# Graph attention, a KAN spline layer and three graph convolutions

A Trainium2 kernel in raw Bass, and a series of changes to it. Each change is traced through the code, then its result is given.

The kernel runs one hand-written instruction stream per engine and orders the streams with counting semaphores. For each of ten tiles of nodes, DVE and ScalarE build a row of attention weights in the three slots of `EX`, split it into high and low fp16 halves in `HL`, and the sync queue transposes the halves into `AT`. The PE multiplies them with `hH` and `hL` into PSUM banks 4 to 7, counted by `agg_unit`, and ScalarE empties the banks into `AGG`. A spline layer then works in 24 turns: ScalarE and DVE evaluate the basis in scratch that reuses the attention buffers, while the weights in `WKf` are split into fp16 pairs unit by unit under `wk_high` and `wk_low`. Layer normalisation and three graph layers follow.

## The inputs

The reference program's inputs, by name, type and shape:

~~~text
x: float32 [1250, 512]
src: int32 [20000]
dst: int32 [20000]
L0_gnn_W: float32 [512, 512]
L0_gnn_a: float32 [1024, 1]
L0_gnn_base_w: float32 [512, 512]
L0_gnn_spline_w: float32 [512, 512, 8]
L1_gnn_W: float32 [3, 512, 512]
L1_gnn_b: float32 [3, 512]
L1_gnn_gamma: float32 [3, 512]
L1_gnn_beta: float32 [3, 512]
~~~

## The kernel

This version passes the check below. Parts that the changes do not touch are left out, as marked.

~~~python
from contextlib import ExitStack
import concourse.bass as bass
from concourse import mybir
F32 = mybir.dt.float32
F32R = mybir.dt.float32r
F16 = mybir.dt.float16
BF16 = mybir.dt.bfloat16
I32 = mybir.dt.int32
ALU = mybir.AluOpType
ACT = mybir.ActivationFunctionType
AX = mybir.AxisListType.X
P = 128
N = 1250
D = 512
E = 20000
LAYERS = 3
NT = -(-N // P)
NP = NT * P
DC = D // P
NG = 3
G = 418
NGP = NG * G
TAIL = N - (NT - 1) * P
LASTG = N - (NG - 1) * G
STRIP = 4
FINE = 32
KS = 5
WIN = P // FINE
STRIPS = NP // STRIP
THR = STRIPS + 2
VIS = 16
GROUPS = STRIPS // VIS
MOV = NT * STRIP
PER_BANK = VIS // 2
SLOT_SETS = ((0, 4 * VIS), (4 * VIS, STRIPS))
SUB = 16
STEPS = NP // SUB
WIDE = NT * SUB
CHUNKS = KS * P // WIN
EP = CHUNKS * P
NO_NODE = 4096
FAN = 4
BUFS = 3
LOTS = CHUNKS // VIS
SPL = 8
KB = SPL + 1
BLK = DC * D
INV_STEP = 2.5
LEAK = 0.2
BEND = 1 - LEAK
EPS = 1e-5
PAIR = 2
UNITS = KB * DC // PAIR
HALVES = DC // PAIR
TWINS = SPL // 2
TURNS = TWINS * HALVES
RING = 6
EARLY = 2
EXS = 4
YB = 4
SQUARE_BLOCKS = KB
FIRST_TILES = 5
V_STATS = {1: (0, 1), 2: (2,), 5: (5, 6), 6: (7, 8)}
V_DONE = {2: (0, 3), 7: (5, 9)}
S_STATS = {0: 4, 6: 9}
VECTORS_AT = {1: (0, 1), 2: (2, 3)}
VECTORS_OUT, BOUND_AT = 3, 4
BOUND = 1.02
ORDER, ORDER_SUM, ORDER_FLAG = 3, 5, 6
ROOTS_A, ROOTS_B = 2, 8
SCALES_A, SCALES_B = 4, 10
TURN_AT = (5, 6, 8, 9, 11, 12, 14, 15, 16, 17)
COLS = 4
ROW_AT, ST_AT, WA_AT, NORM_AT = 256, 384, 448, 460
ROUND_AT = 2
GROUP_TILES = ((0, 2), (2, 4), (4, 6), (6, 8), (8, 10))
OUT_AFTER = {3: 0, 5: 1, 7: 2}
ROWS_AT = (11, 17)
SCALE_STEP, SQUARES_STEP = 6, 4
WEIGHTS_AT = {7: 0, 8: 1}
AGG_NEEDED = (2, 4, 5)
DEG_AT = 256
SLOTS = 2
ERING = 3
HALF = 2 * P
WEIGHT_SCALE = 4096.0
LATE = 8
LATE_TURN = (0, 1, 1, 2, 2, 3, 3, 4, 5, 6)
XH_FREE = 9
XL_FREE = 14
LN_TILES = ((0, 6), (6, 10))
MEAN_BANKS = (4, 5, 0)
PIECES = [(c, 0, N) for c in range(DC - 1)] + [(DC - 1, g * G, min((g + 1) * G, N)) for g in range(NG)]
VAR_BANKS = (6, 1)
SUM_BANK = (7, 4, 4)
def build(nc, x, xT, src_flat, dst_flat, WT, a_c, wk, gwT, gvec, outT):
    c16_dram = nc.dram_tensor("c16_scratch", (P, NT, NP), F16, kind="Internal").ap()
    dv_dram = nc.dram_tensor("dv_scratch", (NP,), F32, kind="Internal").ap()
    with ExitStack() as ctx:
        def sem(name):
            return ctx.enter_context(nc.semaphore(name))
        base = 16512
        used = {}
        def at(name, col, shape, dt):
            size = 1
            for s in shape:
                size *= s
            size = size * (2 if dt in (F16, BF16) else 4)
            used[name] = (col, col + -(-size // 4))
            return nc.alloc_sbuf_tensor_at(name, [P, *shape], dt, offset=base + 4 * col)
        Z1, Z2, Z3, Z4, Z5 = 0, 12800, 31232, 36352, 50432
        AT = at("AT", Z1, [SLOTS, 2, NT, HALF], F16)
        SHIFTED = at("SHIFTED", Z1 + 5120, [NP], F32)
        OMW = at("OMW", Z1, [2, VIS, WIDE], F16)
# ... lines 115 to 124 left out
        JST = at("JST", Z1 + 4096, [2, D], F16)
        BF = at("BF", Z1 + 4608, [KS, THR], F16)
# ... lines 127 to 130 left out
        XT = at("XT", Z1, [DC, NGP], F32)
        LNS = at("LNS", Z1 + 5024, [NP], F32)
# ... lines 133 to 135 left out
        GWH = at("GWH", Z2, [DC, D], F32R)
        XH = at("XH", Z2 + 2048, [DC, NP], F32R)
        XL = at("XL", Z2 + 7168, [DC, NP], F32R)
        GSQ = at("GSQ", Z2 + 16384, [BLK], F16)
        GSQ1 = at("GSQ1", Z2 + 12288, [BLK], F16)
        GWf = at("GWf", Z4 + 11520, [DC, D], F32)
        GWL = at("GWL", Z2 + 16384, [DC, D], F32R)
        hx = at("hx", Z3, [NT, D], F32)
        EX = at("EX", Z4 + 2560, [ERING, NP], F32)
        MSK = at("MSK", Z4 + 2560, [ERING, 2 * NP], F16)
        HL = at("HL", Z4 + 6400, [2, 2, NP], F16)
        AGG = at("AGG", Z3, [DC, NGP], F32)
        Z = at("Z", Z3, [DC, NGP], F32)
        hH = at("hH", Z4, [NT, D], F16)
        hL = at("hL", Z4 + 11520, [NT, D], F16)
        OR = at("OR", Z4 + 5120, [BUFS, VIS, P], F16)
        OM = at("OM", Z4 + 8192, [BUFS, VIS, MOV], F16)
        jI = at("jI", Z4 + 9160, [STRIPS], I32)
        drise = at("drise", Z4 + 9480, [KS, FINE], F32)
        jrise = at("jrise", Z4 + 9640, [KS, FINE], F32)
        rises = at("rises", Z4 + 9800, [STRIPS], F32)
        rI = at("rI", Z4 + 10120, [STRIPS], I32)
        JSD = at("JSD", Z4 + 8960, [P], F32)
        UC = PAIR * G
        kx = at("kx", Z4 + 3400, [7, UC], F32)
        kr, ka, kb = kx[:, 0:3, :], kx[:, 3:5, :], kx[:, 5:7, :]
        ks2 = [at("ks0", Z1 + 11424, [UC], F32), at("ks1", Z4 + 2560, [UC], F32)]
        kh2 = at("kh", Z4, [2, 2, UC], F16)
        kh = [kh2[:, 0, :, :], kh2[:, 1, :, :]]
        km = at("km", Z4 + 1672, [UC], F16)
        BHL = at("BHL", Z1 + 6400, [RING, 2, PAIR, G], F16)
        sqs = [at("sq0", Z4 + 3400, [DC, G], F32), at("sq1", Z4 + 5072, [DC, G], F32), at("sq2", Z4, [DC, G], F32)]
        lnxs = [at("lnx0", Z4 + 6744, [G], F32), at("lnx1", Z4 + 7168, [G], F32), at("lnx2", Z4 + 1672, [G], F32)]
        lnps = [at("lnp0", Z4 + 7592, [G], F32), at("lnp1", Z4 + 8016, [G], F32), at("lnp2", Z4 + 2096, [G], F32)]
        YH = at("YH", Z4 + 3400, [NT, D], F16)
        YL = at("YL", Z4 + 5960, [NT, D], F16)
        z5 = [Z5]
        def small(name, shape, dt=F32):
            h = at(name, z5[0], shape, dt)
            z5[0] = -(-used[name][1] // 8) * 8
            return h
        ident = small("ident", [P])
# ... lines 178 to 210 left out
        def later_small(name, shape, dt=F32):
            h = at(name, y5[0], shape, dt)
            y5[0] = -(-used[name][1] // 8) * 8
            return h
# ... lines 215 to 227 left out
        LOW = at("LOW", dvb_at, [NP], F32)
# ... lines 229 to 236 left out
        bank = ctx.enter_context(nc.psum_tensor("bank", [P, 8, 512], F32))
# ... lines 238 to 321 left out
        agg_out = sem("agg_out")
        xpad_set = sem("xpad_set")
        sumsq_set = sem("sumsq_set")
        sumsq_done = sem("sumsq_done")
        wscale_set = sem("wscale_set")
        wk_high = sem("wk_high")
        wk_low = sem("wk_low")
        c16_out = sem("c16_out")
        c16_in = sem("c16_in")
        k_far = sem("k_far")
        k_near = sem("k_near")
        k_clip = sem("k_clip")
        k_sq = sem("k_sq")
# ... lines 335 to 367 left out
        def wk_in(i):
            return wk_odd if i % 2 else wk_even
        def wk_count(i):
            return 16 * (i // 2 + 1)
        def each(ap, n):
            return bass.AP(ap.tensor, ap.offset, [ap.ap[0], [0, n], ap.ap[1]])
        def rows_of(row, n):
            return bass.AP(row.tensor, row.offset, [row.ap[0], [0, n], [FAN, row.ap[1][1] // FAN], [1, FAN]])
        def fanned(index, n):
            return bass.AP(index.tensor, index.offset, [index.ap[0], index.ap[1], [0, n // FAN], [1, FAN]])
        def down(col):
            return bass.AP(col.tensor, col.offset, [col.ap[0], [0, P]])
        def fours(onehot):
            return onehot.rearrange("p k (a b) -> p k a b", b=FAN)
        def ex(s):
            return EX[:, s % ERING, :]
        def mask_of(s):
            return MSK[:, s % ERING, 0:NP]
        def place(s):
            return s % (2 * SLOTS), 16 * (s // (2 * SLOTS) + 1)
        def turned(s, part):
            return AT[:, s // 2 % SLOTS, part, :, s % 2 * P:(s % 2 + 1) * P]
        def width_of(i):
            t0, t1 = GROUP_TILES[i]
            return min(t1 * P, NGP) - t0 * P
        def columns_of(i, part, j):
            t0 = GROUP_TILES[i][0]
            return AT[:, t0 // 2 % SLOTS, part, j, t0 % 2 * P:t0 % 2 * P + width_of(i)]
        def sums_of(i, k):
            return bank[:, 4 + k, 0:width_of(i)]
        def pair_done(p):
            return DC * (p + 1)
        flat_bank = bank[:, :, :].rearrange("p b c -> p (b c)")
        trow = flat_bank[:, 0:NP]
        def twin(n):
            return n // TURNS, TWINS - 1 - n % TURNS // HALVES, n % HALVES
        def weights(u):
            return WK0[:, u, :, :] if u < 2 else WKh[:, u - 2, :, :]
        def raw_weights(u):
            return WKf[:, u // 2, u % 2 * (BLK // 2):(u % 2 + 1) * (BLK // 2)]
        def ks(i):
            return ks2[i % 2]
        def silu_item(g, h):
            return g * HALVES + h + (2 * TURNS if g == NG - 1 else 0)
        def turn_item(n):
            return 2 * HALVES + n + (HALVES if n >= 2 * TURNS else 0)
        def silu_unit(g, h):
            return g * HALVES + h + (4 * TURNS if g == NG - 1 else 0)
        def turn_unit(n):
            return 2 * HALVES + 2 * n + (HALVES if n >= 2 * TURNS else 0)
        def wide(ap, m):
            return bass.AP(ap.tensor, ap.offset, [ap.ap[0], ap.ap[1], [0, m]])
        block = ctx.enter_context(nc.Block())
        @block.sync
        def _(sp):
# ... lines 423 to 431 left out
            sp.dma_start(hx[:, FIRST_TILES:NT - 1, :], x[FIRST_TILES * P:(NT - 1) * P, :].rearrange("(t p) d -> p t d", p=P)
                         ).then_inc(x_in, 16)
            sp.dma_start(hx[0:TAIL, NT - 1, :], x[(NT - 1) * P:N, :]).then_inc(x_in, 16)
            for i in range(KB):
                if i >= 2:
                    sp.wait_ge(wk_in(i - 2), wk_count(i - 2))
                sp.dma_start(WKf[:, i, :].rearrange("p (c o) -> p c o", c=DC),
                             wk[i * D:(i + 1) * D, :].rearrange("(c p) o -> p c o", p=P)).then_inc(wk_in(i), 16)
            sp.dma_start(gpar[:, :, :, :], gvec).then_inc(gpar_in, 16)
            for s in range(NT):
                q, _ = place(s)
                if s // 2 >= SLOTS:
                    sp.wait_ge(agg_unit, pair_done(s // 2 - SLOTS))
                sp.wait_ge(att_high, s + 1)
                sp.dma_start(turned(s, 0), HL[:, s % 2, 0, :], transpose=True).then_inc(hi_in[q], 16)
                sp.wait_ge(att_low, s + 1)
                sp.dma_start(turned(s, 1), HL[:, s % 2, 1, :], transpose=True).then_inc(lo_in[q], 16)
                for t in range(2 * s, min(2 * s + 2, NT)):
                    sp.dma_start(c16_dram[:, t, :], C16[:, t, :]).then_inc(c16_out, 16)
            sp.wait_ge(agg_unit, DC * len(GROUP_TILES))
            sp.dma_start(XT[:, :, 0:N], xT.rearrange("(c p) n -> p c n", p=P)).then_inc(xT_in, 16)
            for l in range(LAYERS):
                if l > 0:
                    sp.wait_ge(gw_low, l)
                    sp.wait_ge(gw_squares, l)
                sp.dma_start(GWf[:, :, :], gwT[l].rearrange("(c p) o -> p c o", p=P)).then_inc(gw_in, 16)
                if l == 0:
# ... lines 459 to 464 left out
                    sp.wait_ge(c16_out, 16 * NT)
                    sp.dma_start(C16[:, :, :], c16_dram).then_inc(c16_in, 16)
            for i, (c, n0, n1) in enumerate(PIECES):
                sp.wait_ge(out_set, i + 1)
                sp.dma_start(outT[c * P:(c + 1) * P, n0:n1], Z[:, c, n0:n1]).then_inc(stored, 16)
            sp.wait_ge(stored, 16 * len(PIECES))
        @block.gpsimd
        def _(pool):
            nc.gpsimd.memset(hx[:, NT - 1, :], 0.0).then_inc(pads_set, 1)
            nc.gpsimd.iota(thr[:, :], pattern=[[STRIP, THR]], base=0, channel_multiplier=0,
                           allow_small_or_imprecise_dtypes=True)
# ... lines 476 to 481 left out
            nc.gpsimd.iota(koff[:, :], pattern=[[WIDE, STEPS]], base=0, channel_multiplier=0,
                           allow_small_or_imprecise_dtypes=True).then_inc(consts_set, 1)
            nc.gpsimd.memset(ident[:, :], 0.0)
            pool.drain()
            nc.gpsimd.affine_select(out=ident[:, :], in_=ident[:, :], compare_op=ALU.not_equal, fill=1.0, base=0,
                                    pattern=[[-1, P]], channel_multiplier=1)
            pool.drain()
            nc.gpsimd.tensor_copy(ident16[:, :], ident[:, :]).then_inc(consts_set, 1)
            for t in range(NT):
                pool.wait_ge(h_high, t + 1)
                nc.gpsimd.tensor_tensor(hL[:, t, :], hx[:, t, :], hH[:, t, :], ALU.subtract).then_inc(h_low, 1)
            pool.wait_ge(agg_unit, DC * len(GROUP_TILES))
            nc.gpsimd.memset(XT[:, :, N:NGP], 0.0).then_inc(xpad_set, 1)
            nc.gpsimd.memset(LNS[:, NGP:NP], 0.0).then_inc(xpad_set, 1)
            def split_weights(l):
                pool.wait_ge(gw_high, l + 1)
                nc.gpsimd.tensor_tensor(GWL[:, :, :], GWf[:, :, :], GWH[:, :, :].bitcast(F32), ALU.subtract
                                        ).then_inc(gw_low, 1)
            pool.wait_ge(wk_low, 2 * KB)
            pool.wait_ge(gw_squares, 1)
            split_weights(0)
            pool.wait_ge(k_used, (NG - 1) * UNITS + RING + XH_FREE)
            nc.gpsimd.memset(XH[:, :, N:NP].bitcast(F32), 0.0).then_inc(xpads_zero, 1)
            pool.wait_ge(k_used, (NG - 1) * UNITS + RING + XL_FREE)
            nc.gpsimd.memset(XL[:, :, N:NP].bitcast(F32), 0.0).then_inc(xpads_zero, 1)
            pool.wait_ge(c16_in, 16)
            for t in range(NT):
                d = C16[:, t, t * P:(t + 1) * P]
                nc.gpsimd.tensor_tensor(d, d, ident16[:, :], ALU.add).then_inc(cf_set, 1)
            for l in range(1, LAYERS):
                pool.wait_ge(y_done, NT * l)
                split_weights(l)
        @block.scalar
        def _(act):
# ... lines 516 to 520 left out
            def rows_fanned(i):
                k0, k1 = SLOT_SETS[i]
                act.wait_ge(split_done, i + 1)
                nc.scalar.copy(rwin[:, k0:k1, :], wide(rI[:, k0:k1], FAN)).then_inc(rwin_set, 1)
# ... lines 525 to 548 left out
            def activations(t):
                act.wait_ge(ln_rows, 1 if t < FIRST_TILES else 2)
                nc.scalar.activation(hx[:, t, :], hx[:, t, :], ACT.Relu, bias=lnr[:, 1, t:t + 1],
                                     scale=lnr[:, 0, t:t + 1]).then_inc(h_rows, 1)
            def turned(t):
                act.wait_ge(h_turned, t + 1)
                if t >= 2:
                    act.wait_ge(strow_done, t - 1)
                nc.scalar.copy(hT[:, t % 2, :, :], bank[:, 3, :]).then_inc(h_cols, 1)
# ... lines 558 to 562 left out
            def columns_out():
                act.wait_ge(st_done, NT)
                nc.scalar.copy(st[:, :, :].rearrange("p t k -> p (t k)"), bank[:, 2, ST_AT:ST_AT + NT * COLS]
                               ).then_inc(st_set, 1)
# ... lines 567 to 575 left out
            def vector_bound():
                act.wait_ge(wa_norm, 1)
                nc.scalar.activation(bnd[:, 0:1], bank[:, 2, NORM_AT:NORM_AT + 1], ACT.Sqrt, bias=tiny[:, 0:1],
                                     scale=BOUND * D).then_inc(bound_in, 1)
# ... lines 580 to 616 left out
            def exponential(s):
                act.wait_ge(bent, s + 1)
                act.wait_ge(exp_bias, s + 1)
                nc.scalar.activation(ex(s), ex(s), ACT.Exp, bias=bex[:, s:s + 1]).then_inc(exps, 1)
            def weight_high(s):
                act.wait_ge(inv_set, s + 1)
                if s >= 2:
                    q, full = place(s - 2)
                    act.wait_ge(hi_in[q], full)
                nc.scalar.mul(HL[:, s % 2, 0, :], ex(s), rden[:, s:s + 1]).then_inc(att_high, 1)
            def aggregated(i, k0, k1):
                t0 = GROUP_TILES[i][0] * P
                for k in range(k0, k1):
                    act.wait_ge(agg_unit, DC * i + k + 1)
                    nc.scalar.mul(AGG[:, k, t0:t0 + width_of(i)], sums_of(i, k), 1.0 / WEIGHT_SCALE).then_inc(agg_out, 1)
            def weights_high(u):
                act.wait_ge(wscale_set, 1)
                if u >= 2:
                    act.wait_ge(wk_low, u - 1)
                nc.scalar.mul(weights(u)[:, 0, :], raw_weights(u), wsc[:, 0:1]).then_inc(wk_high, 1)
            exponential(0)
            exponential(1)
            weight_high(0)
            for s in range(1, NT):
                weight_high(s)
                if s + 1 < NT:
                    exponential(s + 1)
                if s - 1 in OUT_AFTER:
                    aggregated(OUT_AFTER[s - 1], 2, DC)
                if s in OUT_AFTER:
                    aggregated(OUT_AFTER[s], 0, 2)
                if s in WEIGHTS_AT:
                    weights_high(WEIGHTS_AT[s])
            nc.scalar.activation(mv[:, 1, 0:1], tiny[:, 0:1], ACT.Silu)
            def agg_half(g, h):
                return AGG[:, PAIR * h:PAIR * h + PAIR, g * G:(g + 1) * G]
            def as_half(ap):
                return ap.rearrange("p (c n) -> p c n", c=PAIR)
            def middle(n):
                g, j, h = twin(n)
                if n >= 3:
                    act.wait_ge(k_cube, n - 2)
                nc.scalar.activation(as_half(kr[:, n % 3, :]), agg_half(g, h), ACT.Abs, bias=cen[:, j:j + 1],
                                     scale=INV_STEP).then_inc(k_far, 1)
            def nearest(n):
                act.wait_ge(k_far, n + 1)
                nc.scalar.activation(kr[:, n % 3, :], kr[:, n % 3, :], ACT.Abs, bias=cen[:, 4:5]).then_inc(k_near, 1)
            def clipped(n):
                act.wait_ge(k_near, n + 1)
                if n >= 2:
                    act.wait_ge(k_cube, n - 1)
                nc.scalar.activation(ka[:, n % 2, :], kr[:, n % 3, :], ACT.Relu, bias=cen[:, 5:6], scale=-1.0)
                nc.scalar.activation(kr[:, n % 3, :], kr[:, n % 3, :], ACT.Relu, bias=cen[:, 6:7], scale=-1.0
                                     ).then_inc(k_clip, 1)
            def scratch_free(i):
                if i >= 2:
                    act.wait_ge(k_low, i - 1)
            def squares_of(n, i):
                act.wait_ge(k_clip, n + 1)
                scratch_free(i)
                nc.scalar.activation(ks(i)[:, :], ka[:, n % 2, :], ACT.Square, scale=(1.0 / 6.0) ** 0.5)
                if n >= 2:
                    act.wait_ge(k_val, n - 1)
                nc.scalar.activation(kb[:, n % 2, :], kr[:, n % 3, :], ACT.Square, scale=(4.0 / 6.0) ** 0.5
                                     ).then_inc(k_sq, 1)
            def silu_of(g, h):
                act.wait_ge(agg_out, DC * AGG_NEEDED[g])
                scratch_free(silu_item(g, h))
                nc.scalar.activation(as_half(ks(silu_item(g, h))[:, :]), agg_half(g, h), ACT.Silu).then_inc(k_silu, 1)
            def silu_high(g, h):
                act.wait_ge(k_silu, g * HALVES + h + 1)
                act.wait_ge(k_used, silu_unit(g, h) + 1)
                nc.scalar.copy(BHL[:, silu_unit(g, h) % RING, 0, :, :], as_half(ks(silu_item(g, h))[:, :])
                               ).then_inc(k_high, 1)
            def turn_high(n):
                act.wait_ge(k_val, n + 1)
                if n >= 2:
                    act.wait_ge(k_lower, n - 1)
                nc.scalar.copy(kh[n % 2][:, 0, :], ks(turn_item(n))[:, :]).then_inc(k_high, 1)
            act.wait_ge(c16_out, 16 * NT)
            silu_of(0, 0)
            act.wait_ge(att_low, NT)
            silu_of(0, 1)
            silu_high(0, 0)
            silu_high(0, 1)
            aggregated(3, 0, DC)
            weights_high(2)
            weights_high(3)
            silu_of(1, 0)
            silu_of(1, 1)
            silu_high(1, 0)
            silu_high(1, 1)
            weights_high(4)
            weights_high(5)
            for s in (NT - 2, NT - 1):
                q, full = place(s)
                act.wait_ge(hi_in[q], full)
                act.wait_ge(lo_in[q], full)
            middle(0)
            nearest(0)
            clipped(0)
            squares_of(0, turn_item(0))
            aggregated(4, 0, DC)
            weights_high(6)
            weights_high(7)
            turn_high(0)
            middle(1)
            nearest(1)
            clipped(1)
            middle(2)
            nearest(2)
            for u in range(LATE, 2 * KB):
                if LATE_TURN[u - LATE] == 0:
                    weights_high(u)
            for n in range(1, NG * TURNS):
                i = turn_item(n)
                if n == 2 * TURNS:
                    silu_of(2, 0)
                    turn_high(n - 1)
                    silu_of(2, 1)
                    silu_high(2, 0)
                squares_of(n, i)
                if n + 1 < NG * TURNS:
                    clipped(n + 1)
                if n + 2 < NG * TURNS:
                    middle(n + 2)
                if n == 2 * TURNS:
                    silu_high(2, 1)
                elif n >= 2:
# ... lines 746 to 752 left out
            def gw_squared(l, out):
                act.wait_ge(gw_in, 16 * (l + 1))
                nc.scalar.activation(out[:, :], GWf[:, :, :].rearrange("p c o -> p (c o)"), ACT.Square,
                                     accum_out=gsx[:, l, 0:1]).then_inc(gw_squares, 1)
            def width(g):
                return min((g + 1) * G, N) - g * G
            def high_part(g):
                act.wait_ge(ln_dev, g + 1)
                y = slice(g * G, g * G + width(g))
                nc.scalar.activation(XH[:, :, y], AGG[:, :, y], ACT.Relu).then_inc(x_high, 1)
            def squared(g):
                act.wait_ge(ln_dev, g + 1)
                nc.scalar.activation(sqs[g][:, :, :], AGG[:, :, g * G:(g + 1) * G], ACT.Square).then_inc(ln_sqr, 1)
            def deviations(i):
                t = slice(*LN_TILES[i])
# ... lines 768 to 770 left out
            def feature_high(l, t):
                act.wait_ge(y_done, l * NT + (t + 1))
                if l == 0:
                    act.wait_ge(ln_inv, 1 if t < LN_TILES[0][1] else 2)
                else:
                    act.wait_ge(gw_scale, l + 1)
                nc.scalar.mul(YH[:, t, :], bank[:, YB + t % YB, :], dvl[:, l, t:t + 1]).then_inc(y_high, 1)
            act.wait_ge(deg_read, 1)
            nc.scalar.activation(dvc[:, :], dvc[:, :], ACT.Sqrt, bias=1.0).then_inc(degs_out, 1)
# ... lines 780 to 820 left out
        def _(dve):
            V = nc.vector
# ... lines 823 to 837 left out
            def flat2(ap):
                return ap.rearrange("p a b -> p (a b)")
# ... lines 840 to 863 left out
            def stationary(buf, index):
                V.tensor_tensor(fours(OR[:, buf, :, :]), rows_of(iota[:, 0:P], VIS), fanned(index, P), ALU.is_equal)
            def moving(buf, index, ready):
                V.tensor_tensor(fours(OM[:, buf, :, :]), rows_of(iota[:, 0:MOV], VIS), fanned(index, MOV), ALU.is_equal
                                ).then_inc(ready, 1)
            def moving_wide(buf, index, ready):
                V.tensor_tensor(fours(OMW[:, buf, :, :]), rows_of(iota[:, :], VIS), fanned(index, WIDE), ALU.is_equal
                                ).then_inc(ready, 1)
            def row_sums(t):
# ... lines 873 to 876 left out
                V.bn_stats(bnx[:, t, :], hx[:, t, :])
            def row_moments(t0, t1):
                dve.drain()
                for t in range(t0, t1):
                    ins = V.bn_aggr(mvx[:, t, :], bnx[:, t, :])
                ins.then_inc(x_stats, 1)
            def row_scales(i, t0, t1, t2):
                dve.wait_ge(ln_rowstd, i + 1)
                V.reciprocal(lnr[:, 0, t0:t2], lnr[:, 0, t0:t2])
                dve.drain()
                V.scalar_tensor_tensor(lnr[:, 1, t0:t1], mvx[:, t0:t1, 0:1].rearrange("p t k -> p (t k)"), -1.0,
                                       lnr[:, 0, t0:t1], ALU.mult, ALU.mult)
                V.tensor_tensor(lnr[:, 1, t1:t2], mv[:, 1, t1:t2], lnr[:, 0, t1:t2], ALU.mult).then_inc(ln_rows, 1)
            def block_squares():
                dve.wait_ge(sq_done, 1)
                V.tensor_tensor_reduce(out=JSD[:, :], in0=ident[:, :], in1=bank[:, 3, 0:P], scale=1.0, scalar=0.0,
                                       op0=ALU.mult, op1=ALU.add, accum_out=wss[:, 0:1]).then_inc(sq_read, 1)
            def order_check():
                V.tensor_tensor(drise[:, :, :], dT[:, :, 1:FINE + 1], dT[:, :, 0:FINE], ALU.subtract)
# ... lines 896 to 901 left out
            def order_flag():
                dve.wait_ge(rises_done, 1)
                V.tensor_tensor(flag[0:1, 2:3], bank[0:1, 0, 0:1], flag[0:1, 1:2], ALU.add)
                dve.drain()
                V.tensor_copy(ctl[0:1, :], flag[0:1, 2:3]).then_inc(ctl_set, 1)
            def rounded(t):
                dve.wait_ge(h_rows, t + 1)
                V.tensor_copy(hH[:, t, :], hx[:, t, :]).then_inc(h_high, 1)
            def bounds():
                dve.wait_ge(bound_in, 1)
                V.tensor_scalar(bnd[:, 1:2], bnd[:, 0:1], LEAK, None, ALU.mult).then_inc(bound_set, 1)
            split(0)
            for n in range(GROUPS):
                if n >= BUFS:
                    dve.wait_ge(sub_counted, n - BUFS + 1)
                if n in (0, 4):
                    dve.wait_ge(rwin_set, 1 if n == 0 else 2)
                    dve.wait_ge(kwin_set, 1 if n == 0 else 2)
                stationary(n % BUFS, rwin[:, n * VIS:(n + 1) * VIS, :])
                moving(n % BUFS, kwin[:, n * VIS:(n + 1) * VIS, :], onehots)
# ... lines 922 to 942 left out
            with dve.If(bad > 0):
# ... lines 944 to 967 left out
                                  ).then_inc(g_copied, 1)
                dve.wait_ge(g_copied, 1 + STEPS)
            V.memset(junk[:, 0:1], 0.0).then_inc(counts_final, 1)
            def largest(s):
                if s >= ERING:
                    dve.wait_ge(att_low, s - ERING + 1)
                V.tensor_scalar(mask_of(s), C16[:, s, :], 1.0, None, ALU.min).then_inc(mask_set, 1)
                dve.wait_ge(rows_copied, 3)
                dve.wait_ge(mask_set, s + 1)
                V.tensor_tensor_reduce(out=mask_of(s), in0=mask_of(s), in1=SHIFTED[:, :], scale=1.0, scalar=0.0,
                                       op0=ALU.mult, op1=ALU.max, accum_out=mx[:, 0, s:s + 1]).then_inc(masked, 1)
            def bias_column(s):
                t = slice(s, s + 1)
# ... lines 981 to 983 left out
                dve.drain()
                V.tensor_tensor(bex[:, t], mx[:, 1, t], mx[:, 2, t], ALU.min).then_inc(exp_bias, 1)
            def bent_row(s):
                dve.wait_ge(masked, s + 1)
                V.scalar_tensor_tensor(ex(s), trow, st[:, s, 2:3], LOW[:, :], ALU.add, ALU.max).then_inc(bent, 1)
# ... lines 989 to 996 left out
            def attention_low(s):
                dve.wait_ge(att_high, s + 1)
                if s >= 2:
                    q, full = place(s - 2)
                    dve.wait_ge(lo_in[q], full)
                V.scalar_tensor_tensor(HL[:, s % 2, 1, :], ex(s), rden[:, s:s + 1], HL[:, s % 2, 0, :], ALU.mult, ALU.subtract
                                       ).then_inc(att_low, 1)
            dve.wait_ge(sub_counted, GROUPS)
            dve.wait_ge(sub_copied, GROUPS)
            dve.wait_ge(st_done, NT)
            dve.wait_ge(st_set, 1)
            def weight_scale():
                dve.wait_ge(sumsq_done, 1)
                V.tensor_scalar(wsc[:, 1:2], bank[:, 3, 0:1], 1e-30, None, ALU.add)
                dve.drain()
                V.tensor_scalar(wsi[:, 0:1], wsc[:, 1:2].bitcast(I32), 23, None, ALU.arith_shift_right)
                dve.drain()
                V.tensor_scalar(wsi[:, 1:2], wsi[:, 0:1], 125, None, ALU.subtract)
                dve.drain()
                V.tensor_scalar(wsi[:, 0:1], wsi[:, 1:2], 1, None, ALU.arith_shift_right)
                dve.drain()
                V.tensor_scalar(wsi[:, 1:2], wsi[:, 0:1], -1, 141, ALU.mult, ALU.add)
                dve.drain()
                V.tensor_scalar(wsc[:, 0:1].bitcast(I32), wsi[:, 1:2], 23, None, ALU.arith_shift_left).then_inc(wscale_set, 1)
                dve.wait_ge(wscale_set, 1)
                V.reciprocal(wsc[:, 1:2], wsc[:, 0:1])
            def weights_low(m):
                dve.wait_ge(wk_high, m + 1)
                V.scalar_tensor_tensor(weights(m)[:, 1, :], raw_weights(m), wsc[:, 0:1], weights(m)[:, 0, :],
                                       ALU.mult, ALU.subtract).then_inc(wk_low, 1)
            def flat(ap):
                return ap.rearrange("p c n -> p (c n)")
            def cube_outer(n, i):
                dve.wait_ge(k_sq, n + 1)
                V.tensor_tensor(ks(i)[:, :], ka[:, n % 2, :], ks(i)[:, :], ALU.mult)
            def cube_inner(n):
                V.tensor_tensor(kb[:, n % 2, :], kr[:, n % 3, :], kb[:, n % 2, :], ALU.mult).then_inc(k_cube, 1)
            def spline(n, i):
                dve.wait_ge(k_cube, n + 1)
                V.tensor_tensor(ks(i)[:, :], ks(i)[:, :], kb[:, n % 2, :], ALU.subtract).then_inc(k_val, 1)
            def above(n):
                g, j, h = twin(n)
                dve.wait_ge(agg_out, DC * AGG_NEEDED[g])
                V.tensor_scalar(km[:, :].rearrange("p (c n) -> p c n", c=PAIR),
                                AGG[:, PAIR * h:PAIR * h + PAIR, g * G:(g + 1) * G], (j - 1.5) / INV_STEP, None,
                                ALU.is_ge).then_inc(k_mask, 1)
            def silu_low(g, h):
                i = silu_item(g, h)
                dve.wait_ge(k_high, i + 1)
                slot = BHL[:, silu_unit(g, h) % RING, :, :, :]
                V.tensor_tensor(flat(slot[:, 1, :, :]), ks(i)[:, :], flat(slot[:, 0, :, :]), ALU.subtract).then_inc(k_low, 1)
            def turn_low(n):
                i = turn_item(n)
                dve.wait_ge(k_high, i + 1)
                V.tensor_tensor(kh[n % 2][:, 1, :], ks(i)[:, :], kh[n % 2][:, 0, :], ALU.subtract).then_inc(k_low, 1)
            def both(u):
                return BHL[:, u % RING, :, :, :].rearrange("p i c n -> p i (c n)")
            def upper(n):
                u = turn_unit(n)
                dve.wait_ge(k_low, turn_item(n) + 1)
                dve.wait_ge(k_mask, n + 1)
                dve.wait_ge(k_used, u + 1)
                mask = bass.AP(km[:, :].tensor, km[:, :].offset, [km[:, :].ap[0], [0, 2], km[:, :].ap[1]])
                V.tensor_tensor(both(u), kh[n % 2], mask, ALU.mult).then_inc(k_upper, 1)
            def lower(n):
                u = turn_unit(n)
                dve.wait_ge(k_upper, n + 1)
                dve.wait_ge(k_used, u + 2)
                V.tensor_tensor(both(u + 1), kh[n % 2], both(u), ALU.subtract).then_inc(k_lower, 1)
            def copied(g):
                dve.wait_ge(k_used, g * UNITS + (UNITS + RING))
# ... lines 1068 to 1086 left out
            for s in range(2, NT):
# ... lines 1088 to 1094 left out
                if s == SQUARES_STEP:
                    block_squares()
                    dve.wait_ge(degs_done, 1)
                    V.tensor_copy(dvc[:, :], bank[:, 3, DEG_AT:DEG_AT + NT]).then_inc(deg_read, 1)
                    dve.wait_ge(sq_read, 1)
                    V.tensor_copy(wsc[:, 0:1], wss[:, 0:1]).then_inc(sumsq_set, 1)
                if s == SCALE_STEP:
                    weight_scale()
            weights_low(0)
            weights_low(1)
            silu_low(0, 0)
            silu_low(0, 1)
            weights_low(2)
            weights_low(3)
            silu_low(1, 0)
            silu_low(1, 1)
            weights_low(4)
            weights_low(5)
            cube_outer(0, turn_item(0))
            cube_inner(0)
            spline(0, turn_item(0))
            dve.wait_ge(agg_unit, DC * len(GROUP_TILES))
            weights_low(6)
            weights_low(7)
            above(0)
            turn_low(0)
            upper(0)
            lower(0)
            for u in range(LATE, 2 * KB):
                if LATE_TURN[u - LATE] == 0:
                    weights_low(u)
            def input_bounds():
                dve.wait_ge(gpar_in, 16)
                V.memset(gsx[:, 0, 1:2], 2.0)
                for l in range(1, LAYERS):
                    for k in range(2):
                        q = gpar[:, 1 + k, l, :]
                        V.tensor_tensor_reduce(out=gxj[:, l - 1, k, :], in0=q, in1=q, scale=1.0, scalar=0.0, op0=ALU.mult,
                                               op1=ALU.add, accum_out=gxw[:, l - 1, k:k + 1])
                dve.drain()
                for l in range(1, LAYERS):
                    ins = V.scalar_tensor_tensor(gsx[:, l, 1:2], gxw[:, l - 1, 0:1], float(NGP), gxw[:, l - 1, 1:2],
                                                 ALU.mult, ALU.add)
                ins.then_inc(gx_set, 1)
            for n in range(1, NG * TURNS):
                i = turn_item(n)
                fresh = n in (1, 2 * TURNS)
                if n == 2 * TURNS:
                    above(n - 1)
                    turn_low(n - 1)
                    upper(n - 1)
                    lower(n - 1)
                    silu_low(2, 0)
                if n >= TURNS and n % TURNS == TURNS // 2:
                    copied(n // TURNS - 1)
                if n == TURNS + 2:
                    input_bounds()
                cube_outer(n, i)
                if not fresh:
                    above(n - 1)
                    turn_low(n - 1)
                elif n > 1:
                    silu_low(2, 1)
                cube_inner(n)
                if not fresh:
                    upper(n - 1)
                spline(n, i)
                if not fresh:
# ... lines 1163 to 1175 left out
            def added(g):
                chunk_sum(lnxs[g][:, :], XT[:, :, g * G:(g + 1) * G], lnps[g], ln_added)
# ... lines 1178 to 1183 left out
            def squares_added(g):
                dve.wait_ge(ln_sqr, g + 1)
                dve.drain()
                chunk_sum(LNS[:, g * G:(g + 1) * G], sqs[g], lnps[g], ln_sqadded)
# ... lines 1188 to 1218 left out
            def feature_low(l, t):
                dve.wait_ge(y_high, l * NT + (t + 1))
                V.scalar_tensor_tensor(YL[:, t, :], bank[:, YB + t % YB, :], dvl[:, l, t:t + 1], YH[:, t, :],
                                       ALU.mult, ALU.subtract).then_inc(y_low, 1)
# ... lines 1223 to 1294 left out
        def _(pe):
# ... lines 1296 to 1330 left out
            def block_squares(i):
                pe.wait_ge(wk_in(i), wk_count(i))
                top = WKf[:, i, :].bitcast(BF16).rearrange("p (n k) -> p n k", k=2)[:, :, 1]
                for q in range(BLK // P):
                    part = top[:, q * P:(q + 1) * P]
                    ins = mm(bank[:, 3, 0:P], part, part, start=(i == 0 and q == 0),
                             stop=(i == SQUARE_BLOCKS - 1 and q == BLK // P - 1))
                if i == SQUARE_BLOCKS - 1:
                    ins.then_inc(sq_done, 1)
            def vector_norm():
                pe.wait_ge(wa_squared, 1)
                mm(bank[:, 2, NORM_AT:NORM_AT + 1], ones[:, :], wsum[:, 0:1], start=True, stop=True).then_inc(wa_norm, 1)
# ... lines 1343 to 1392 left out
            with pe.If(bad > 0):
# ... lines 1394 to 1399 left out
                with pe.Fori(0, STEPS) as n:
                    pe.wait_ge(g_copied, n + 1)
                    mm(window, later[0:1, :], iota[0:1, :], start=True, stop=False)
                    with pe.Fori(0, LOTS // 2) as q:
                        for i in range(2):
# ... lines 1405 to 1407 left out
                            ins.then_inc(g_onehots_used, 1)
                    mm(window, later[0:1, :], iota[0:1, :], start=False, stop=True).then_inc(g_counted, 1)
                pe.wait_ge(g_copied, 1 + STEPS)
            pe.wait_ge(sub_copied, GROUPS)
            pe.wait_ge(consts_set, 2)
            def degrees():
                for t in range(NT):
                    for s in range(NT):
                        ins = mm(bank[:, 3, DEG_AT + t:DEG_AT + t + 1], C16[:, s, t * P:(t + 1) * P], ones16[:, 0:1],
                                 start=(s == 0), stop=(s == NT - 1))
                ins.then_inc(degs_done, 1)
            degrees()
            for i in range(SQUARE_BLOCKS):
                block_squares(i)
            def attend(i, k):
                out = sums_of(i, k)
                t0, t1 = GROUP_TILES[i]
                for s in range(t0, t1):
                    q, full = place(s)
                    pe.wait_ge(hi_in[q], full)
                for j in range(NT):
                    for lhs in (hH, hL):
                        mm(out, lhs[:, j, k * P:(k + 1) * P], columns_of(i, 0, j), start=(j == 0 and lhs is hH), stop=False)
                for s in range(t0, t1):
                    q, full = place(s)
                    pe.wait_ge(lo_in[q], full)
                for j in range(NT):
                    ins = mm(out, hH[:, j, k * P:(k + 1) * P], columns_of(i, 1, j), start=False, stop=(j == NT - 1))
                ins.then_inc(agg_unit, 1)
            pe.wait_ge(h_low, NT)
            for i, (t0, t1) in enumerate(GROUP_TILES):
                for k in range(DC):
                    if i >= 1:
                        pe.wait_ge(agg_out, DC * (i - 1) + k + 1)
                    attend(i, k)
                if i == 1:
                    pe.wait_ge(sumsq_set, 1)
                    mm(bank[:, 3, 0:1], ones[:, :], wsc[:, 0:1], start=True, stop=True).then_inc(sumsq_done, 1)
            def means(g):
                pe.wait_ge(ln_added, g + 1)
                mm(bank[:, MEAN_BANKS[g], 0:G], ones[:, :], lnxs[g][:, :], start=True, stop=True).then_inc(ln_sum, 1)
            def variances(i):
                pe.wait_ge(ln_sqadded, i + 2)
# ... lines 1451 to 1455 left out
            def weight_norm(l):
                pe.wait_ge(gw_squares, l + 1)
                pe.wait_ge(gx_set, 1)
                mm(bank[:, SUM_BANK[l], 0:2], ones[:, :], gsx[:, l, :], start=True, stop=True).then_inc(gw_sums, 1)
            def unit(g, u, v):
                for o in range(DC):
# ... lines 1462 to 1469 left out
            def silu_units(g):
                for h in range(HALVES):
                    pe.wait_ge(k_low, silu_item(g, h) + 1)
                    unit(g, h, silu_unit(g, h))
            pe.wait_ge(masked, NT)
            pe.wait_ge(bent, NT)
            pe.wait_ge(wscale_set, 1)
            pe.wait_ge(wk_low, HALVES)
            silu_units(0)
            pe.wait_ge(agg_out, DC * len(GROUP_TILES))
            silu_units(1)
            for g in range(NG):
# ... lines 1482 to 1553 left out
_ORDER = ["x", "xT", "src_flat", "dst_flat", "WT", "a_c", "wk", "gwT", "gvec"]
def kernel(**inputs):
# ... lines 1556 to 1580 left out
    aps = [nc.dram_tensor(f"in_{k}", arrays[k].shape, mybir.dt.from_np(arrays[k].dtype), kind="ExternalInput").ap()
           for k in _ORDER]
    out = nc.dram_tensor("outT", (D, N), F32, kind="ExternalOutput").ap()
# ... lines 1584 to 1587 left out
~~~

## The check

Each version is built for the chip and then run in the instruction-level simulator with its race detector on. The run must end, and the outputs must be finite and agree with the reference within bounds. A version can fail by a data race (a PSUM bank conflict among them), a semaphore race, a deadlock, NaN or inf, wrong values, a read of memory that it has not written, or a refusal by the build. The simulator fills memory that was never written with NaN and refuses most reads of bytes that still belong to an earlier tile.

## Change 1, to the kernel above

This one passes the check and is taken as given; a later change starts from it.

~~~diff
--- before.py
+++ after.py
@@ -77,7 +77,6 @@
 OUT_AFTER = {3: 0, 5: 1, 7: 2}
 ROWS_AT = (11, 17)
 SCALE_STEP, SQUARES_STEP = 6, 4
-WEIGHTS_AT = {7: 0, 8: 1}
 AGG_NEEDED = (2, 4, 5)
 DEG_AT = 256
 SLOTS = 2
@@ -325,6 +324,7 @@
         sumsq_done = sem("sumsq_done")
         wscale_set = sem("wscale_set")
         wk_high = sem("wk_high")
+        wk_early = sem("wk_early")
         wk_low = sem("wk_low")
         c16_out = sem("c16_out")
         c16_in = sem("c16_in")
@@ -490,6 +490,11 @@
             for t in range(NT):
                 pool.wait_ge(h_high, t + 1)
                 nc.gpsimd.tensor_tensor(hL[:, t, :], hx[:, t, :], hH[:, t, :], ALU.subtract).then_inc(h_low, 1)
+            pool.wait_ge(wscale_set, 1)
+            for u in range(LATE):
+                if u >= 2:
+                    pool.wait_ge(wk_low, u - 1)
+                nc.gpsimd.tensor_scalar(weights(u)[:, 0, :], raw_weights(u), wsc[:, 0:1], None, ALU.mult).then_inc(wk_early, 1)
             pool.wait_ge(agg_unit, DC * len(GROUP_TILES))
             nc.gpsimd.memset(XT[:, :, N:NGP], 0.0).then_inc(xpad_set, 1)
             nc.gpsimd.memset(LNS[:, NGP:NP], 0.0).then_inc(xpad_set, 1)
@@ -645,8 +650,6 @@
                     aggregated(OUT_AFTER[s - 1], 2, DC)
                 if s in OUT_AFTER:
                     aggregated(OUT_AFTER[s], 0, 2)
-                if s in WEIGHTS_AT:
-                    weights_high(WEIGHTS_AT[s])
             nc.scalar.activation(mv[:, 1, 0:1], tiny[:, 0:1], ACT.Silu)
             def agg_half(g, h):
                 return AGG[:, PAIR * h:PAIR * h + PAIR, g * G:(g + 1) * G]
@@ -700,14 +703,10 @@
             silu_high(0, 0)
             silu_high(0, 1)
             aggregated(3, 0, DC)
-            weights_high(2)
-            weights_high(3)
             silu_of(1, 0)
             silu_of(1, 1)
             silu_high(1, 0)
             silu_high(1, 1)
-            weights_high(4)
-            weights_high(5)
             for s in (NT - 2, NT - 1):
                 q, full = place(s)
                 act.wait_ge(hi_in[q], full)
@@ -717,8 +716,6 @@
             clipped(0)
             squares_of(0, turn_item(0))
             aggregated(4, 0, DC)
-            weights_high(6)
-            weights_high(7)
             turn_high(0)
             middle(1)
             nearest(1)
@@ -1021,7 +1018,10 @@
                 dve.wait_ge(wscale_set, 1)
                 V.reciprocal(wsc[:, 1:2], wsc[:, 0:1])
             def weights_low(m):
-                dve.wait_ge(wk_high, m + 1)
+                if m < LATE:
+                    dve.wait_ge(wk_early, m + 1)
+                else:
+                    dve.wait_ge(wk_high, m + 1 - LATE)
                 V.scalar_tensor_tensor(weights(m)[:, 1, :], raw_weights(m), wsc[:, 0:1], weights(m)[:, 0, :],
                                        ALU.mult, ALU.subtract).then_inc(wk_low, 1)
             def flat(ap):
@@ -1100,29 +1100,14 @@
                     V.tensor_copy(wsc[:, 0:1], wss[:, 0:1]).then_inc(sumsq_set, 1)
                 if s == SCALE_STEP:
                     weight_scale()
-            weights_low(0)
-            weights_low(1)
             silu_low(0, 0)
             silu_low(0, 1)
-            weights_low(2)
-            weights_low(3)
+            for u in range(4):
+                weights_low(u)
             silu_low(1, 0)
             silu_low(1, 1)
-            weights_low(4)
-            weights_low(5)
-            cube_outer(0, turn_item(0))
-            cube_inner(0)
-            spline(0, turn_item(0))
-            dve.wait_ge(agg_unit, DC * len(GROUP_TILES))
-            weights_low(6)
-            weights_low(7)
-            above(0)
-            turn_low(0)
-            upper(0)
-            lower(0)
-            for u in range(LATE, 2 * KB):
-                if LATE_TURN[u - LATE] == 0:
-                    weights_low(u)
+            for u in range(4, LATE):
+                weights_low(u)
             def input_bounds():
                 dve.wait_ge(gpar_in, 16)
                 V.memset(gsx[:, 0, 1:2], 2.0)
@@ -1136,9 +1121,9 @@
                     ins = V.scalar_tensor_tensor(gsx[:, l, 1:2], gxw[:, l - 1, 0:1], float(NGP), gxw[:, l - 1, 1:2],
                                                  ALU.mult, ALU.add)
                 ins.then_inc(gx_set, 1)
-            for n in range(1, NG * TURNS):
+            for n in range(NG * TURNS):
                 i = turn_item(n)
-                fresh = n in (1, 2 * TURNS)
+                fresh = n in (0, 2 * TURNS)
                 if n == 2 * TURNS:
                     above(n - 1)
                     turn_low(n - 1)
~~~

## Change 2, to the kernel above

This one passes the check and is taken as given; some later changes start from it.

~~~diff
--- before.py
+++ after.py
@@ -76,6 +76,8 @@
 GROUP_TILES = ((0, 2), (2, 4), (4, 6), (6, 8), (8, 10))
 OUT_AFTER = {3: 0, 5: 1, 7: 2}
 ROWS_AT = (11, 17)
+OWN_MASKS = 2
+HIGH_FIRST = (0, 1, 2, 3, 4)
 SCALE_STEP, SQUARES_STEP = 6, 4
 WEIGHTS_AT = {7: 0, 8: 1}
 AGG_NEEDED = (2, 4, 5)
@@ -446,7 +448,7 @@
                 sp.dma_start(turned(s, 0), HL[:, s % 2, 0, :], transpose=True).then_inc(hi_in[q], 16)
                 sp.wait_ge(att_low, s + 1)
                 sp.dma_start(turned(s, 1), HL[:, s % 2, 1, :], transpose=True).then_inc(lo_in[q], 16)
-                for t in range(2 * s, min(2 * s + 2, NT)):
+                for t in range(2 * s - 2, 2 * s) if 1 <= s <= NT // 2 else ():
                     sp.dma_start(c16_dram[:, t, :], C16[:, t, :]).then_inc(c16_out, 16)
             sp.wait_ge(agg_unit, DC * len(GROUP_TILES))
             sp.dma_start(XT[:, :, 0:N], xT.rearrange("(c p) n -> p c n", p=P)).then_inc(xT_in, 16)
@@ -487,9 +489,6 @@
                                     pattern=[[-1, P]], channel_multiplier=1)
             pool.drain()
             nc.gpsimd.tensor_copy(ident16[:, :], ident[:, :]).then_inc(consts_set, 1)
-            for t in range(NT):
-                pool.wait_ge(h_high, t + 1)
-                nc.gpsimd.tensor_tensor(hL[:, t, :], hx[:, t, :], hH[:, t, :], ALU.subtract).then_inc(h_low, 1)
             pool.wait_ge(agg_unit, DC * len(GROUP_TILES))
             nc.gpsimd.memset(XT[:, :, N:NGP], 0.0).then_inc(xpad_set, 1)
             nc.gpsimd.memset(LNS[:, NGP:NP], 0.0).then_inc(xpad_set, 1)
@@ -634,11 +633,21 @@
                 if u >= 2:
                     act.wait_ge(wk_low, u - 1)
                 nc.scalar.mul(weights(u)[:, 0, :], raw_weights(u), wsc[:, 0:1]).then_inc(wk_high, 1)
+            def mask(s):
+                act.wait_ge(counts_final, 1)
+                act.wait_ge(mask_set, s)
+                if s >= ERING:
+                    act.wait_ge(att_low, s - ERING + 1)
+                nc.scalar.activation(mask_of(s), C16[:, s, :], ACT.Sign).then_inc(mask_set, 1)
             exponential(0)
             exponential(1)
             weight_high(0)
             for s in range(1, NT):
                 weight_high(s)
+                if s == 1:
+                    mask(2)
+                if s + 2 < NT:
+                    mask(s + 2)
                 if s + 1 < NT:
                     exponential(s + 1)
                 if s - 1 in OUT_AFTER:
@@ -907,6 +916,8 @@
             def rounded(t):
                 dve.wait_ge(h_rows, t + 1)
                 V.tensor_copy(hH[:, t, :], hx[:, t, :]).then_inc(h_high, 1)
+                dve.wait_ge(h_high, t + 1)
+                V.tensor_tensor(hL[:, t, :], hx[:, t, :], hH[:, t, :], ALU.subtract).then_inc(h_low, 1)
             def bounds():
                 dve.wait_ge(bound_in, 1)
                 V.tensor_scalar(bnd[:, 1:2], bnd[:, 0:1], LEAK, None, ALU.mult).then_inc(bound_set, 1)
@@ -971,7 +982,8 @@
             def largest(s):
                 if s >= ERING:
                     dve.wait_ge(att_low, s - ERING + 1)
-                V.tensor_scalar(mask_of(s), C16[:, s, :], 1.0, None, ALU.min).then_inc(mask_set, 1)
+                if s < OWN_MASKS:
+                    V.tensor_scalar(mask_of(s), C16[:, s, :], 1.0, None, ALU.min).then_inc(mask_set, 1)
                 dve.wait_ge(rows_copied, 3)
                 dve.wait_ge(mask_set, s + 1)
                 V.tensor_tensor_reduce(out=mask_of(s), in0=mask_of(s), in1=SHIFTED[:, :], scale=1.0, scalar=0.0,
@@ -1419,7 +1431,7 @@
             degrees()
             for i in range(SQUARE_BLOCKS):
                 block_squares(i)
-            def attend(i, k):
+            def attend_high(i, k):
                 out = sums_of(i, k)
                 t0, t1 = GROUP_TILES[i]
                 for s in range(t0, t1):
@@ -1428,6 +1440,9 @@
                 for j in range(NT):
                     for lhs in (hH, hL):
                         mm(out, lhs[:, j, k * P:(k + 1) * P], columns_of(i, 0, j), start=(j == 0 and lhs is hH), stop=False)
+            def attend_low(i, k):
+                out = sums_of(i, k)
+                t0, t1 = GROUP_TILES[i]
                 for s in range(t0, t1):
                     q, full = place(s)
                     pe.wait_ge(lo_in[q], full)
@@ -1439,7 +1454,12 @@
                 for k in range(DC):
                     if i >= 1:
                         pe.wait_ge(agg_out, DC * (i - 1) + k + 1)
-                    attend(i, k)
+                    attend_high(i, k)
+                    if i not in HIGH_FIRST:
+                        attend_low(i, k)
+                if i in HIGH_FIRST:
+                    for k in range(DC):
+                        attend_low(i, k)
                 if i == 1:
                     pe.wait_ge(sumsq_set, 1)
                     mm(bank[:, 3, 0:1], ones[:, :], wsc[:, 0:1], start=True, stop=True).then_inc(sumsq_done, 1)
~~~

## Change 3, on top of change 1

~~~diff
--- before.py
+++ after.py
@@ -77,6 +77,7 @@
 OUT_AFTER = {3: 0, 5: 1, 7: 2}
 ROWS_AT = (11, 17)
 SCALE_STEP, SQUARES_STEP = 6, 4
+WEIGHTS_AT = {7: 0, 8: 1}
 AGG_NEEDED = (2, 4, 5)
 DEG_AT = 256
 SLOTS = 2
@@ -324,7 +325,6 @@
         sumsq_done = sem("sumsq_done")
         wscale_set = sem("wscale_set")
         wk_high = sem("wk_high")
-        wk_early = sem("wk_early")
         wk_low = sem("wk_low")
         c16_out = sem("c16_out")
         c16_in = sem("c16_in")
@@ -490,11 +490,6 @@
             for t in range(NT):
                 pool.wait_ge(h_high, t + 1)
                 nc.gpsimd.tensor_tensor(hL[:, t, :], hx[:, t, :], hH[:, t, :], ALU.subtract).then_inc(h_low, 1)
-            pool.wait_ge(wscale_set, 1)
-            for u in range(LATE):
-                if u >= 2:
-                    pool.wait_ge(wk_low, u - 1)
-                nc.gpsimd.tensor_scalar(weights(u)[:, 0, :], raw_weights(u), wsc[:, 0:1], None, ALU.mult).then_inc(wk_early, 1)
             pool.wait_ge(agg_unit, DC * len(GROUP_TILES))
             nc.gpsimd.memset(XT[:, :, N:NGP], 0.0).then_inc(xpad_set, 1)
             nc.gpsimd.memset(LNS[:, NGP:NP], 0.0).then_inc(xpad_set, 1)
@@ -650,6 +645,8 @@
                     aggregated(OUT_AFTER[s - 1], 2, DC)
                 if s in OUT_AFTER:
                     aggregated(OUT_AFTER[s], 0, 2)
+                if s in WEIGHTS_AT:
+                    weights_high(WEIGHTS_AT[s])
             nc.scalar.activation(mv[:, 1, 0:1], tiny[:, 0:1], ACT.Silu)
             def agg_half(g, h):
                 return AGG[:, PAIR * h:PAIR * h + PAIR, g * G:(g + 1) * G]
@@ -703,10 +700,14 @@
             silu_high(0, 0)
             silu_high(0, 1)
             aggregated(3, 0, DC)
+            weights_high(2)
+            weights_high(3)
             silu_of(1, 0)
             silu_of(1, 1)
             silu_high(1, 0)
             silu_high(1, 1)
+            weights_high(4)
+            weights_high(5)
             for s in (NT - 2, NT - 1):
                 q, full = place(s)
                 act.wait_ge(hi_in[q], full)
@@ -716,6 +717,8 @@
             clipped(0)
             squares_of(0, turn_item(0))
             aggregated(4, 0, DC)
+            weights_high(6)
+            weights_high(7)
             turn_high(0)
             middle(1)
             nearest(1)
@@ -1018,10 +1021,7 @@
                 dve.wait_ge(wscale_set, 1)
                 V.reciprocal(wsc[:, 1:2], wsc[:, 0:1])
             def weights_low(m):
-                if m < LATE:
-                    dve.wait_ge(wk_early, m + 1)
-                else:
-                    dve.wait_ge(wk_high, m + 1 - LATE)
+                dve.wait_ge(wk_high, m + 1)
                 V.scalar_tensor_tensor(weights(m)[:, 1, :], raw_weights(m), wsc[:, 0:1], weights(m)[:, 0, :],
                                        ALU.mult, ALU.subtract).then_inc(wk_low, 1)
             def flat(ap):
~~~

The change returns the first LATE weight units from GpSimd to ScalarE under `wk_high`, and keeps the DVE order of the version before it. Two things are to be checked: whether the `wk_high` and `wk_low` waits of `weights_high` and `weights_low` can all be met in the two engines' orders, and whether `above(0)` writes `km` only after the PE's last read of `hH`.

ScalarE raises `wk_high` to 2 in steps 7 and 8 of its tile loop, and its `silu_high(0, 0)` and `silu_high(0, 1)` wait on no weight. DVE's two `silu_low(0, h)` therefore pass, and `weights_low(0)` and `weights_low(1)` bring `wk_low` to 2. `weights_high(2)` and `weights_high(3)` need 1 and 2, and DVE answers with 3 and 4. After the `silu_high(1, h)` pair, units 4 and 5 need 3 and 4, and units 6 and 7 need 5 and 6. Between units 5 and 6 ScalarE asks DVE only for `k_low` 3, in `squares_of(0, turn_item(0))`, which `silu_low(1, 0)` has given. `turn_high(0)`, the first to need `spline(0)`, stands behind unit 7, so no circle closes.

`km` lies at Z4 + 1672, inside the 2560 words of `hH`. DVE calls `above(0)` at n = 1, after `cube_outer(1)` has waited for `k_sq` 2. The first increment precedes `aggregated(4, 0, DC)`, but the second, from `squares_of(1)`, follows it, and it has waited for `agg_unit` 20, set by the last matmul of the last attend.

Verdict: it passes the check.

Result: the version passed the check.

## Change 4, on top of change 2

This one passes the check and is taken as given; a later change starts from it.

~~~diff
--- before.py
+++ after.py
@@ -440,14 +440,22 @@
                 sp.dma_start(WKf[:, i, :].rearrange("p (c o) -> p c o", c=DC),
                              wk[i * D:(i + 1) * D, :].rearrange("(c p) o -> p c o", p=P)).then_inc(wk_in(i), 16)
             sp.dma_start(gpar[:, :, :, :], gvec).then_inc(gpar_in, 16)
-            for s in range(NT):
-                q, _ = place(s)
+            def turn_high(s):
+                sp.wait_ge(att_high, s + 1)
+                sp.dma_start(turned(s, 0), HL[:, s % 2, 0, :], transpose=True).then_inc(hi_in[place(s)[0]], 16)
+            def turn_low(s):
+                sp.wait_ge(att_low, s + 1)
+                sp.dma_start(turned(s, 1), HL[:, s % 2, 1, :], transpose=True).then_inc(lo_in[place(s)[0]], 16)
+            turn_high(0)
+            turn_high(1)
+            turn_low(0)
+            turn_low(1)
+            for s in range(1, NT):
                 if s // 2 >= SLOTS:
                     sp.wait_ge(agg_unit, pair_done(s // 2 - SLOTS))
-                sp.wait_ge(att_high, s + 1)
-                sp.dma_start(turned(s, 0), HL[:, s % 2, 0, :], transpose=True).then_inc(hi_in[q], 16)
-                sp.wait_ge(att_low, s + 1)
-                sp.dma_start(turned(s, 1), HL[:, s % 2, 1, :], transpose=True).then_inc(lo_in[q], 16)
+                if s > 1:
+                    turn_high(s)
+                    turn_low(s)
                 for t in range(2 * s - 2, 2 * s) if 1 <= s <= NT // 2 else ():
                     sp.dma_start(c16_dram[:, t, :], C16[:, t, :]).then_inc(c16_out, 16)
             sp.wait_ge(agg_unit, DC * len(GROUP_TILES))
~~~

## Change 5, on top of change 4

~~~diff
--- before.py
+++ after.py
@@ -649,6 +649,7 @@
                 nc.scalar.activation(mask_of(s), C16[:, s, :], ACT.Sign).then_inc(mask_set, 1)
             exponential(0)
             exponential(1)
+            mask(2)
             weight_high(0)
             for s in range(1, NT):
                 weight_high(s)
~~~

The change adds a call of `mask(2)` on ScalarE between `exponential(1)` and `weight_high(0)`. Two things are to be checked: whether every `mask_set` count waited for by `mask` and `largest` stands for the masks written up to that step, and whether nothing on ScalarE writes `mask_of(2)` once `largest(2)` has started on it, other than `exponential(2)`.

DVE writes masks 0 and 1 itself, since `OWN_MASKS` is 2, and brings `mask_set` to 2. ScalarE now calls `mask(2)` twice: the new call, and the old one under `if s == 1:`. Each waits for `mask_set` 2 and adds 1, giving 3 and 4. `largest(3)` asks for 4, so that count is reached before `mask(3)` has written anything.

Both calls write `mask_of(2)`, slot 2 of `MSK`. Between them stand `weight_high(0)` and `weight_high(1)`, which wait for `inv_set` 1 and 2. In the version it starts from, the only `mask(2)` came after `weight_high(1)`, so DVE must raise `inv_set` to 2 before `largest(2)` passes its wait for 3, and DVE is unchanged. The second call's own `mask_set` 2 is met by DVE's masks alone. No wait on ScalarE up to the second call needs the first call's increment, so the two writes of the slot are unordered: a data race at the second call.

A strict FIFO engine would leave equal bytes there. `largest(2)`, released at 3, also works in place with no order against the rewrite of the slot; the unordered pair of writes needs no DVE progress past `inv_set` 2, so it stands whether or not `largest(2)` has begun.

Verdict: it fails with a data race.

Result: the version failed with a data race.

~~~text
RaceCondition: Single-core race (core 0)
WRITE(MSK_82) without proper synchronization with prior op WRITE(MSK_82) which is Activation instruction #83, but this WRITE is only synchronized with Activation instructions through #82.
Prior Instruction I-509 : ACT Activation wait:S[mask_set]>=2 out=[dt.float16@MSK_82_set+5120:[[7680, 128], [1, 1280]]] in=[dt.float16@C16_52_set+2560:[[12800, 128], [1, 1280]], 0, 1, 0] func=ActivationFunctionType.Sign  update:S[mask_set]++1
Current Instruction I-516 : ACT Activation wait:S[mask_set]>=2 out=[dt.float16@MSK_82_set+5120:[[7680, 128], [1, 1280]]] in=[dt.float16@C16_52_set+2560:[[12800, 128], [1, 1280]], 0, 1, 0] func=ActivationFunctionType.Sign  update:S[mask_set]++1
~~~

## Change 6, on top of change 2

~~~diff
--- before.py
+++ after.py
@@ -77,7 +77,6 @@
 OUT_AFTER = {3: 0, 5: 1, 7: 2}
 ROWS_AT = (11, 17)
 OWN_MASKS = 2
-HIGH_FIRST = (0, 1, 2, 3, 4)
 SCALE_STEP, SQUARES_STEP = 6, 4
 WEIGHTS_AT = {7: 0, 8: 1}
 AGG_NEEDED = (2, 4, 5)
@@ -641,11 +640,10 @@
                 nc.scalar.activation(mask_of(s), C16[:, s, :], ACT.Sign).then_inc(mask_set, 1)
             exponential(0)
             exponential(1)
+            mask(2)
             weight_high(0)
             for s in range(1, NT):
                 weight_high(s)
-                if s == 1:
-                    mask(2)
                 if s + 2 < NT:
                     mask(s + 2)
                 if s + 1 < NT:
@@ -1431,7 +1429,7 @@
             degrees()
             for i in range(SQUARE_BLOCKS):
                 block_squares(i)
-            def attend_high(i, k):
+            def attend(i, k):
                 out = sums_of(i, k)
                 t0, t1 = GROUP_TILES[i]
                 for s in range(t0, t1):
@@ -1440,9 +1438,6 @@
                 for j in range(NT):
                     for lhs in (hH, hL):
                         mm(out, lhs[:, j, k * P:(k + 1) * P], columns_of(i, 0, j), start=(j == 0 and lhs is hH), stop=False)
-            def attend_low(i, k):
-                out = sums_of(i, k)
-                t0, t1 = GROUP_TILES[i]
                 for s in range(t0, t1):
                     q, full = place(s)
                     pe.wait_ge(lo_in[q], full)
@@ -1454,12 +1449,7 @@
                 for k in range(DC):
                     if i >= 1:
                         pe.wait_ge(agg_out, DC * (i - 1) + k + 1)
-                    attend_high(i, k)
-                    if i not in HIGH_FIRST:
-                        attend_low(i, k)
-                if i in HIGH_FIRST:
-                    for k in range(DC):
-                        attend_low(i, k)
+                    attend(i, k)
                 if i == 1:
                     pe.wait_ge(sumsq_set, 1)
                     mm(bank[:, 3, 0:1], ones[:, :], wsc[:, 0:1], start=True, stop=True).then_inc(sumsq_done, 1)
~~~

The change moves ScalarE's `mask(2)` ahead of `weight_high(0)` and merges `attend_high` and `attend_low` back into one `attend` per chunk. Two things are to be checked: whether the waits of `mask(2)` can be met before `weight_high(0)` runs, with the `MSK` slot free, and whether `agg_unit` counts from `attend` still match what `aggregated` and the reuse of `AT` wait for.

`mask(2)` waits for `counts_final` 1 and `mask_set` 2; 2 is below `ERING`, so it asks no `att_low`. Just ahead of it ScalarE runs `exponential(1)`, which waits for `bent` 2. DVE gives that in `bent_row(1)`, behind `masked` 2, hence behind `largest(1)`, whose reduction has waited for `mask_set` 2; `counts_final` is earlier in DVE's order. Both waits are already met, with `weight_high(0)` still to come. `mask_of(2)` is slot 2 of three, while `ex(0)` and `ex(1)` hold slots 0 and 1, and the next mask in that slot, `mask(5)`, waits for `att_low` 3. The slot starts at Z4 + 5120, where `OR` lay, and DVE passes `dve.wait_ge(sub_counted, GROUPS)` before its masks. `mask(s + 2)` starts at 3, so each mask is still written once.

`attend(i, k)` runs 20 high products and then 10 low ones into bank 4 + k, with one `start`, and only the last adds 1 to `agg_unit`. The count is then 4i + k + 1, which is the `DC * i + k + 1` in `aggregated`. `pair_done(p)` is 4(p + 1), reached when all four chunks have read both parts of that pair, so `AT` is overwritten only after its reads.

Verdict: it passes the check.

Result: the version passed the check.
